# A change to a kernel

A Trainium2 kernel in raw Bass. Each change is traced through the code before it is run; then its result is given, and at the end why.

## The inputs

The reference program's inputs, by name, type and shape:

~~~text
x: float32 [1250, 512]
src: int32 [40000]
dst: int32 [40000]
L0_gnn_Wk: float32 [512, 256]
L0_gnn_bk: float32 [256]
L0_gnn_Wq: float32 [512, 256]
L0_gnn_bq: float32 [256]
L0_gnn_Wv: float32 [512, 256]
L0_gnn_bv: float32 [256]
L0_gnn_Wa: float32 [256, 512]
L0_gnn_ba: float32 [512]
L0_gnn_Wf: float32 [512, 512]
L0_gnn_bf: float32 [512]
L0_mix_Wq: float32 [512, 512]
L0_mix_bq: float32 [512]
L0_mix_Wk: float32 [512, 512]
L0_mix_bk: float32 [512]
L0_mix_Wv: float32 [512, 512]
L0_mix_bv: float32 [512]
L0_mix_Wo: float32 [512, 512]
L0_mix_bo: float32 [512]
L0_ffn_ln1_g: float32 [512]
L0_ffn_ln1_b: float32 [512]
L0_ffn_Wr: float32 [512, 64]
L0_ffn_codebook: float32 [64, 64]
L0_ffn_W1: float32 [64, 512, 256]
L0_ffn_b1: float32 [64, 256]
L0_ffn_W2: float32 [64, 256, 512]
L0_ffn_b2: float32 [64, 512]
L0_ffn_Ws1: float32 [512, 1024]
L0_ffn_bs1: float32 [1024]
L0_ffn_Ws2: float32 [1024, 512]
L0_ffn_bs2: float32 [512]
L0_ffn_ffln_g: float32 [512]
L0_ffn_ffln_b: float32 [512]
L0_ffn_Wf1: float32 [512, 256]
L0_ffn_bf1: float32 [256]
L0_ffn_Wf2: float32 [256, 512]
L0_ffn_bf2: float32 [512]
~~~

## The kernel

This version passes the check below. Parts that the changes do not touch are left out, as marked.

~~~python
from contextlib import ExitStack
import numpy as np
import concourse.bass as bass
from concourse import mybir
F32 = mybir.dt.float32
F32R = mybir.dt.float32r
BF16 = mybir.dt.bfloat16
F16 = mybir.dt.float16
I32 = mybir.dt.int32
U32 = mybir.dt.uint32
ALU = mybir.AluOpType
ACT = mybir.ActivationFunctionType
AX = mybir.AxisListType
N, D, P = 1250, 512, 125
T = N // P
KD = D // 128
EDGES = 40000
EC = EDGES // P
EG = 4
GE = EC // EG
W = 20
NB = 10
CX_DVE = 3
CB = 6
WN = W * NB
SLOTS = 3
HEADS, DK = 8, 32
E, TOPK, DFF, DSH = 64, 2, 256, 1024
R = 64
PAIRS0 = E // 2
NP = 52
NB_MAX = 2 * NP
NOBODY = 1 << 20
CHUNKS = [(0, 500), (500, 500), (1000, 250)]
NQ = 1280
THIRDS = [(0, 416), (416, 416), (832, 418)]
WIDE = 448
SETS = HEADS // 2 * len(THIRDS)
TINY = 1.2e-38
COLS = {}
for _name, _n in (("mbq", 4), ("gbq", 2), ("gbk", 2), ("ba", 4), ("bs1", 8), ("bf1", 2), ("g1", 4),
                  ("b1ln", 4), ("gf", 4), ("bfln", 4)):
    COLS[_name] = (sum(n for _, n in COLS.values()), _n)
NCOLS = sum(n for _, n in COLS.values())
ROWS = {"mbk": 0, "mbv": 1, "mbo": 2, "gbf": 3, "bs2": 4, "bf2": 5, "gbv": 6}
class Turns:
    def __init__(self, *stretches):
        self.place, self.who, self.of = {}, [], []
        for ring, base, plan in stretches:
            first = len(self.who)
            for name, consumers in plan:
                for who in consumers:
                    self.place.setdefault(name, []).append(len(self.who))
                    self.who.append(who)
                    self.of.append((ring, base, first))
    def bank(self, name, i):
        g = self.place[name][i]
        ring, base, first = self.of[g]
        return base + (g - first) % ring
    def before(self, name, i):
        g = self.place[name][i]
        ring, _, first = self.of[g]
        return g - ring if g - ring >= first else None
    def filled(self, name, i):
        return self.place[name][i] + 1
    def read(self, g):
        return self.who[g], self.who[:g + 1].count(self.who[g])
    def group_read(self, name, i):
        return self.read(self.place[name][i])
TURNS = Turns((6, 0, [
# ... lines 71 to 109 left out
RING = 6
YB = 8
NORMS = [(0,), (1,), (2, 3), (4, 5), (6, 7), (8, 9)]
def steps_before():
    after = {"mix_q": [0] * 4 + [1, 2] * 4, "mix_kv": [1, 2, 1, 2, 2, 1, 2, 1, 2, 2] * 2,
             "mix_wo": [2, 1, 2, 1, 2, 1, 2, 1, 2, 2], "gnn_qk": [1] * 12, "gnn_v": [1, 1, 1, 0, 1, 1, 1, 0, 1, 1]}
    table, n = {}, 0
    for name in ("mix_q", "mix_kv", "mix_wo", "gnn_qk", "gnn_v"):
        for i, k in enumerate(after[name]):
            table[name, i] = range(n, n + k)
            n += k
    assert n == GE, n
    return table
STEPS = steps_before()
def parts_beside():
    parts = []
    for c, first in enumerate((8, 8, 12, 16)):
# ... lines 127 to 137 left out
BESIDE = parts_beside()
def at_least(eng, sem, value):
    if not isinstance(value, int) or value > 0:
        eng.wait_ge(sem, value)
def block_kernel(nc, A, out):
    ctx = ExitStack()
    with ctx:
        KB = 1024
        base = nc.sbuf_base + (-nc.sbuf_base) % 64
        def at(name, shape, dt, offset):
            return nc.alloc_sbuf_tensor_at(name, shape, dt, offset=base + int(offset))
        def sem(name):
            return ctx.enter_context(nc.semaphore(name))
        fixed = [0]
        def keep(name, shape, dt):
            size = int(np.prod(shape[1:])) * mybir.dt.size(dt)
            off = fixed[0]
            fixed[0] += size + (-size) % 64
            return at(name, shape, dt, off)
# ... lines 157 to 159 left out
        XR = keep("XR", [P, T, D], F32)
# ... lines 161 to 187 left out
        G = fixed[0]
        def ph(name, shape, dt, kb):
            return at(name, shape, dt, G + kb * KB)
        xs = ph("xs", [P, T, D], F32, 0)
        xn = ph("xn", [P, T, D], F32, 20)
        xnT = ph("xnT", [128, KD, N], F32, 40)
        gW = ph("gW", [128, 3, KD, HEADS * DK], F32, 60)
        mW = ph("mW", [128, 3, KD, D], F32, 72)
        mWo = ph("mWo", [128, KD, D], F32, 72)
        V = ph("V", [P, T, HEADS // 2, 3, DK], F32, 80)
# ... lines 198 to 214 left out
        ends = ph("ends", [P, 2, GE], F32, 104.25)
        key = ph("key", [P, EC], F32, 104.875)
        low = ph("low", [P, EC], F16, 106.125)
        iotaW = ph("iotaW", [P, WN], F16, 106.75)
        iotaL = ph("iotaL", [P, 128, EG], F16, 107.25)
        ohA = ph("ohA", [P, SLOTS, 128, EG], BF16, 108.25)
        ohB = ph("ohB", [P, SLOTS, EG, WN], BF16, 111.25)
        Cx = ph("Cx", [128, NB, N + W], F32, 116)
        C = ph("C", [P, T, NQ], F32, 20)
        aggT = ph("aggT", [128, 2, NQ], F32, 70)
        Kst = ph("Kst", [128, 4, N], F32R, 0)
        Qst = ph("Qst", [128, 4, N + 2], F32R, 96)
        att = ph("att", [P, 3, 2, 420], F32, 116)
        sumsT = ph("sumsT", [128, WIDE], F32, 125.875)
        rden = ph("rden", [128, WIDE], F32, 127.625)
        dens = ph("dens", [128, WIDE // 32], F32, 133.5)
        Wa_s = ph("Wa_s", [128, 2, D], F32, 129.5)
        h1T = ph("h1T", [128, KD, N], F32, 40)
        tf = ph("tf", [P, 2, D], F32, 30)
        W1 = [ph(f"W1_{u}", [128, KD, DFF], F32, 134 + 8 * u) for u in range(4)]
        W2 = [ph(f"W2_{u}", [128, 2, D], F32, 138 + 8 * u) for u in range(4)]
        Wf_s = ph("Wf_s", [128, KD, D], F32, 0)
        yz = ph("yz", [P, T, D], F32, 102)
        HM = ph("HM", [P, T, D], F32, 20)
        hT = ph("hT", [128, KD, N], F32, 60)
# ... lines 240 to 294 left out
        ps = ctx.enter_context(nc.psum_tensor("ps", [128, 8 * 512], F32))
        def bank(b, n, p=128, off=0):
            return ps[0:p, b * 512 + off:b * 512 + off + n]
        def set_of(n):
            i, s = divmod(n, T)
            return i, s, i // 3, *THIRDS[i % 3]
        def scores_of(n, w):
            o = (n % 3) * 1024
            return ps[0:P, o:o + 1024].rearrange("p (j n) -> p j n", j=2)[:, :, 0:w]
        def sums_of(i, p0, n, w):
            return bank(6 + i % 2, w, n + p0)[p0:p0 + n]
        qk_d = nc.dram_tensor("qk_d", [2, 2, 2 * 128, N], F32, kind="Internal").ap()
        z_d = nc.dram_tensor("z_d", [N, D], F32, kind="Internal").ap()
        y_d = nc.dram_tensor("y_d", [N * TOPK, D], F32, kind="Internal").ap()
# ... lines 309 to 324 left out
        feat_q = sem("feat_q")
        qT_made = sem("qT_made")
        tk_made, ek_made, kf_made = sem("tk_made"), sem("ek_made"), sem("kf_made")
        kv_summed, kvb_made = sem("kv_summed"), sem("kvb_made")
        kv_used = sem("kv_used")
        split_made = sem("split_made")
        qk_out = [sem(f"qk_out{i}") for i in range(4)]
        ends_local, ends_made = sem("ends_local"), sem("ends_made")
        cx_zero = sem("cx_zero")
        oh_made, c_sum, c_read = sem("oh_made"), sem("c_sum"), sem("c_read")
        levels_made, cx_made = sem("levels_made"), sem("cx_made")
        s_made, s_exp, att_made, att_used = sem("s_made"), sem("s_exp"), sem("att_made"), sem("att_used")
        head_kept = sem("head_kept")
        st_used = sem("st_used")
        wr_scaled, hT_scaled, hT_scaled2 = sem("wr_scaled"), sem("hT_scaled"), sem("hT_scaled2")
        z_made, z_out = sem("z_made"), sem("z_out")
        gap_made, gap_exp, m_made = sem("gap_made"), sem("gap_exp"), sem("m_made")
        comb_made, slots_made = sem("comb_made"), sem("slots_made")
        blocks_made, base_kept, passed_made, owner_made = sem("blocks_made"), sem("base_kept"), sem("passed_made"), sem("owner_made")
        gat_made = sem("gat_made")
        zg_in = [sem(f"zg_in{u}") for u in range(2)]
        idxg_made, idxs_made = sem("idxg_made"), sem("idxs_made")
        tr_done, tr_read, h_done, h_read = sem("tr_done"), sem("tr_read"), sem("h_done"), sem("h_read")
        x_done, x_read, e_done, e_read = sem("x_done"), sem("x_read"), sem("e_done"), sem("e_read")
        y_out = [sem(f"y_out{u}") for u in range(2)]
# ... lines 350 to 354 left out
        def col(name, i, n=1, p=128):
            o = COLS[name][0] + i
            return cols[0:p, o:o + n]
        def row(name, n=D):
            return rows[0:P, ROWS[name], 0:n]
        PARTS = [(0, 112), (112, P)]
        @blk.sync
        def _(sp):
# ... lines 363 to 382 left out
            for h in range(HEADS):
# ... lines 384 to 388 left out
                for j in range(4):
                    d = h * DK
                    sp.dma_start(Kst[32 * j:32 * j + 32, h % 4, :].bitcast(F32), qk_d[1, j // 2, d:d + DK, :]).then_inc(st_in[h % 4], 16)
                    sp.dma_start(Qst[32 * j:32 * j + 32, h % 4, 0:N].bitcast(F32), qk_d[0, j % 2, d:d + DK, :]).then_inc(st_in[h % 4], 16)
            sp.wait_ge(st_used, 3)
            sp.dma_start(Wf_s[:, :, :], A["Wf"].rearrange("(p k) n -> p k n", k=KD)).then_inc(waf_in, 16)
            sp.wait_ge(att_used, SETS * T)
            sp.dma_start(Ws1_s[:, :, :], A["Ws1"].rearrange("(p k) n -> p k n", k=KD)).then_inc(ws1_in, 16)
            sp.wait_ge(filled, TURNS.filled("gnn_f", 9))
# ... lines 398 to 405 left out
            def owners(g):
                return nc.values_load_multi_w_load_instructions(
                    owner[0:1, 4 * g:4 * g + 4] if isinstance(g, int) else owner[0:1, bass.ds(4 * g, 4)],
                    engines=[mybir.EngineType.SP], min_val=0, max_val=E - 1,
                    skip_runtime_bounds_check_because="an expert's number, held to E - 1 as it is made")[1]
            def first_weights(e, s):
                sp.dma_start(W1[s][:, :, :], A["W1"][bass.ds(e, 1)].rearrange("e (p k) f -> p (e k) f", k=KD)).then_inc(w1_in[s], 16)
            def second_weights(e, s):
                sp.dma_start(W2[s][:, :, :], A["W2"][bass.ds(e, 1)].rearrange("e (p m) n -> p (e m) n", m=2)).then_inc(w2_in[s], 16)
            def group_weights(h):
                e = owners(h + 1)
                for u in range(2):
                    at_least(sp, h_done, 2 * h + u + 1)
                    first_weights(e[2 * u], 2 * u)
                    first_weights(e[2 * u + 1], 2 * u + 1)
                    at_least(sp, e_done, 2 * h + u + 1)
                    second_weights(e[2 * u], 2 * u)
                    second_weights(e[2 * u + 1], 2 * u + 1)
            for h in range(-1, PAIRS0 // 2 - 1):
                group_weights(h)
            H = sp.value_load(last[0:1, 0:1], min_val=PAIRS0 // 2 - 1, max_val=NP // 2 - 1)
# ... lines 427 to 445 left out
        def _(gp):
# ... lines 447 to 463 left out
            nc.gpsimd.partition_all_reduce(ends[:, :, :].rearrange("p a g -> p (a g)"), gm[:, :, :].rearrange("p a g -> p (a g)"),
                                           P, bass.bass_isa.ReduceOp.max)
            gp.drain().then_inc(ends_made, 1)
            gp.wait_ge(act_read, TURNS.group_read("xnT", 8)[1])
            gp.wait_ge(dve_read, TURNS.group_read("xnT", 9)[1])
            nc.gpsimd.memset(vt[:, :, :, 128:129], 1.0)
            gp.drain().then_inc(consts, 1)
            gp.wait_ge(rows_in, 16 * len(ROWS))
            gp.wait_ge(xr_set, T)
            gp.wait_ge(kv_summed, 1)
            for t in range(T):
                nc.gpsimd.tensor_tensor(XR[:, t, :], XR[:, t, :], row("mbo"), ALU.add).then_inc(xr_made, 1)
            for i in range(4):
                gp.wait_ge(split_made, i + 1)
                w, m = i // 2, i % 2
                gp.dma_start(qk_d[w, 0, 128 * m:128 * m + 128, :], qk_hi[:, i % 2, :].bitcast(F32)).then_inc(qk_out[i], 16)
                gp.dma_start(qk_d[w, 1, 128 * m:128 * m + 128, :], qk_lo[:, i % 2, :].bitcast(F32)).then_inc(qk_out[i], 16)
            z_v = z_d.rearrange("(t p) d -> t p d", p=P)
            for t in range(T):
                gp.wait_ge(z_made, t + 1)
                gp.dma_start(z_v[t], yz[:, t, :]).then_inc(z_out, 16)
            nc.gpsimd.iota(iotaE_i[:, :], pattern=[[1, E]], base=0, channel_multiplier=0)
            gp.wait_ge(z_out, 16 * T)
            gp.wait_ge(act_read, TURNS.group_read("hT", 7)[1])
            gp.wait_ge(dve_read, TURNS.group_read("hT", 9)[1])
            nc.gpsimd.iota(toki[:, :, :], pattern=[[1, TOPK], [TOPK * P, T]], base=0, channel_multiplier=TOPK)
            nc.gpsimd.iota(iotaB[:, :], pattern=[[1, NB_MAX]], base=0, channel_multiplier=0,
                           allow_small_or_imprecise_dtypes=True)
            nc.gpsimd.iota(iotaR[:, :], pattern=[[1, 128]], base=0, channel_multiplier=0,
                           allow_small_or_imprecise_dtypes=True)
# ... lines 494 to 513 left out
            def wait_alone(s, value, j):
                gp.wait_ge(s, value)
                nc.gpsimd.tensor_tensor(carry[:, j, :], eps[0:1, :], eps[0:1, :], ALU.add)
            def gather(u, idx):
                gp.indirect_dma_start(out=Zg[:, u, :], out_offset=None, in_=z_d,
                                      in_offset=bass.IndirectOffsetOnAxis(ap=idx, axis=0),
                                      bounds_check=N - 1, oob_is_err=False).then_inc(zg_in[u], 16)
            def scatter(u, idx):
                gp.indirect_dma_start(out=y_d, out_offset=bass.IndirectOffsetOnAxis(ap=idx, axis=0),
                                      in_=eo[:, u, :], in_offset=None,
                                      bounds_check=N * TOPK - 1, oob_is_err=False).then_inc(y_out[u], 16)
# ... lines 525 to 537 left out
            H = gp.value_load(last[0:1, 0:1], min_val=PAIRS0 // 2 - 1, max_val=NP // 2 - 1)
# ... lines 539 to 561 left out
        def _(v):
            V_ = nc.vector
            def reads(name, i):
                v.wait_ge(filled, TURNS.filled(name, i))
            def stats(src, mvt, tiles, made):
                for t in tiles:
                    V_.bn_stats(st[:, t, :], src[:, t, :])
                v.drain()
                for t in tiles:
                    V_.bn_aggr(mvt[:, t, :], st[:, t, :])
                v.drain().then_inc(made, 1)
            def inverse_std(count):
                v.wait_ge(ln_std, count)
                V_.reciprocal(rs[:, :], rs[:, :])
                v.drain()
            def normalise(dst, src, mvt, t):
                return V_.tensor_scalar(dst, src, mvt[:, t, 0:1], rs[:, t:t + 1], ALU.subtract, ALU.mult)
            V_.memset(Cx[:, 0:CX_DVE, :], 0.0)
            def x_stats(i):
                v.wait_ge(x_in[i], 16 * len(PARTS))
                stats(xs, mv, (2 * i, 2 * i + 1), ln_var)
            def x_scales(i):
                v.wait_ge(ln_std, i + 1)
                p = slice(2 * i, 2 * i + 2)
                V_.reciprocal(rs[:, p], rs[:, p])
                v.drain()
                V_.scalar_tensor_tensor(nb[:, p].unsqueeze(2), mv[:, p, 0:1], -1.0, rs[:, p].unsqueeze(2), ALU.mult, ALU.mult)
                V_.tensor_scalar(r1[:, p], rs[:, p], 1.0, None, ALU.add)
                v.drain().then_inc(rs_made, 1)
            def xnT_read(t):
                reads("xnT", t)
                V_.tensor_copy(xnT[:, :, t * P:t * P + P],
                               bank(TURNS.bank("xnT", t), 4 * P).rearrange("p (k n) -> p k n", k=4)).then_inc(dve_read, 1)
            def feature(i):
                c, m = divmod(i, KD)
                o, n = CHUNKS[c]
                v.wait_ge(feat_q, i + 1)
                V_.scalar_tensor_tensor(qT[:, m, o:o + n], eq[:, i % 2, 0:n], 1.0, rq[:, i % 2, 0:n],
                                        ALU.min, ALU.add).then_inc(qT_made, 1)
            for i in range(2):
                x_stats(i)
# ... lines 603 to 645 left out
            def one_hots(s, k):
                V_.tensor_tensor(ohA[:, s, :, :], iotaL[:, :, :], low[:, bass.ds(k, EG)].unsqueeze(1).to_broadcast([P, 128, EG]), ALU.is_equal)
                for j in range(EG):
                    i = V_.tensor_scalar(ohB[:, s, j, :], iotaW[:, :], key[:, bass.ds(k + j, 1)], None, ALU.is_equal)
                i.then_inc(oh_made, 1)
            def add_counts(b, o):
                V_.tensor_tensor(Cx[:, :, bass.ds(o, W)], Cx[:, :, bass.ds(o, W)],
                                 bank(b, WN).rearrange("p (q r) -> p q r", q=NB), ALU.add).then_inc(c_read, 1)
            offsets = []
            def offset(g):
                if g % 8 == 0:
                    offsets.extend(nc.values_load_multi_w_load_instructions(
                        place[0:1, g:g + 8], engines=[mybir.EngineType.DVE], min_val=0, max_val=N,
                        skip_runtime_bounds_check_because="the lowest sender of the group, which is under N")[1])
                return offsets[g]
            def counted_before(name, i, part=slice(None)):
                for g in STEPS[name, i][part]:
                    if g:
                        o = offset(g - 1)
                        v.wait_ge(c_sum, g)
                        if g >= 2:
                            v.wait_ge(c_read, g - 1)
                        add_counts(CB + (g - 1) % 2, o)
                    if g + 2 < GE:
                        one_hots((g + 2) % SLOTS, EG * (g + 2))
# ... lines 671 to 682 left out
            for t in range(T):
# ... lines 684 to 693 left out
                v.wait_ge(ek_made, t + 1)
                V_.scalar_tensor_tensor(kf[:, t % 2, :], ek[:, t % 2, :], 1.0, kf[:, t % 2, :], ALU.min, ALU.add).then_inc(kf_made, 1)
                counted_before("mix_kv", 2 * t + 1, slice(1, None))
            v.wait_ge(kv_summed, 1)
# ... lines 698 to 742 left out
            for t in range(T):
                reads("gnn_v", t)
                V_.tensor_tensor(V[:, t, :, 0:3:2, :], bank(TURNS.bank("gnn_v", t), HEADS * DK, P).rearrange("p (h j d) -> p h j d", j=2, d=DK),
                                 row("gbv", HEADS * DK).rearrange("p (h j d) -> p h j d", j=2, d=DK), ALU.add).then_inc(dve_read, 1)
                counted_before("gnn_v", t)
            o = offset(GE - 1)
# ... lines 749 to 751 left out
            L = v.value_load(levels[0:1, 0:1], min_val=1, max_val=N // W + 1)
            with v.If(L > 1):
                with v.Fori(1, L) as l:
                    v.drain()
                    V_.tensor_scalar(key[:, :], key[:, :], -float(WN), None, ALU.add)
                    V_.tensor_scalar(place_f[:, :], place_f[:, :], float(W), float(N), ALU.add, ALU.min)
                    v.drain()
                    V_.tensor_copy(place[:, :], place_f[:, :])
# ... lines 760 to 764 left out
                        add_counts(CB, o)
                        v.drain()
            v.drain().then_inc(cx_made, 1)
            for u in range(1, 30, 2):
                t, part = divmod(u, 3)
                n = 128 * (4, 4, 2)[part]
                reads("cT", u)
                V_.tensor_copy(C[:, t, 512 * part:512 * part + n], bank(TURNS.bank("cT", u), n, P)).then_inc(dve_read, 1)
            v.drain()
            v.wait_ge(act_read, TURNS.group_read("cT", 28)[1])
            V_.memset(ps[:, 6 * 512:].rearrange("p (b n) -> p b n", b=2)[:, :, THIRDS[2][1]:WIDE], 1.0)
            v.drain()
            def keep_heads(i, step):
                pair, (o, w) = i // 3, THIRDS[i % 3]
                w32 = w + -w % 32
                if step < 2:
                    if step == 0:
                        v.wait_ge(att_used, T * i + T)
                    c = slice(224 * step, (224, w32)[step])
                    V_.transpose(sumsT[:, c], sums_of(i, 0, 128, w32)[:, c])
                elif step == 2:
                    v.drain()
                    V_.tensor_scalar(dens[:, 0:w32 // 32], sumsT[:, 0:w32:32], TINY, None, ALU.add)
                    v.drain()
                    V_.reciprocal(dens[:, 0:w32 // 32], dens[:, 0:w32 // 32])
                elif step < 5:
                    if step == 3:
                        v.drain()
                    c = slice(7 * (step - 3), (7, w32 // 32)[step - 3])
                    V_.transpose(rden[:, 32 * c.start:32 * c.stop].rearrange("p (b q) -> p b q", q=32),
                                 dens[:, c].unsqueeze(2).to_broadcast([128, c.stop - c.start, 32]))
                else:
                    if step == 5:
                        v.drain()
                    j, half = divmod(step - 5, 2)
                    h = 2 * pair + j
                    c = slice(208 * half, (208, w)[half])
                    k = V_.scalar_tensor_tensor(aggT[32 * (h % 4):32 * (h % 4) + 32, h // 4, o + c.start:o + c.stop],
                                                sums_of(i, 96 * j, 32, w)[:, c], 0.0, rden[32 * j + 32:32 * j + 64, c], ALU.max, ALU.mult)
                    if step == 8:
                        k.then_inc(head_kept, 1)
            for n in range(SETS * T):
                i, s, pair, o, w = set_of(n)
                v.wait_ge(s_exp, n + 1)
                if n >= 3:
                    v.wait_ge(att_used, n - 2)
                V_.tensor_tensor(att[:, n % 3, :, 0:w], scores_of(n, w), C[:, s, o:o + w].unsqueeze(1).to_broadcast([P, 2, w]), ALU.mult).then_inc(att_made, 1)
                if i >= 1 and s >= 1:
                    keep_heads(i - 1, s - 1)
            for step in range(9):
                keep_heads(SETS - 1, step)
            def spread(src, mvt, t, made):
                V_.bn_stats(st[:, t, :], src)
                v.drain()
                V_.bn_aggr(mvt[:, t, :], st[:, t, :])
                v.drain().then_inc(made, 1)
            def norm_tile(dst, src, mvt, t, std):
                v.wait_ge(std, t + 1)
                V_.reciprocal(rs[:, t:t + 1], rs[:, t:t + 1])
                v.drain()
                return normalise(dst, src, mvt, t)
            for t in range(T + 1):
                if t < T:
                    reads("gnn_f", t)
                    V_.tensor_tensor(tf[:, t % 2, :], bank(TURNS.bank("gnn_f", t), D, P), row("gbf"), ALU.add).then_inc(dve_read, 1)
                    v.drain()
                    V_.scalar_tensor_tensor(XR[:, t, :], tf[:, t % 2, :], 0.0, XR[:, t, :], ALU.max, ALU.add)
                    v.drain()
                    spread(XR[:, t, :], mv, t, y_var)
# ... lines 834 to 845 left out
            for i in range(2):
# ... lines 847 to 850 left out
                for t in range(5 * i, 5 * i + 5):
                    V_.max(top8[:, t, :], prob[:, t, :])
            v.drain()
            V_.tensor_tensor(sm[:, 2, :].unsqueeze(2), top8[:, :, 1:2], top8[:, :, 0:1], ALU.subtract).then_inc(gap_made, 1)
            for t in range(T):
                V_.max_index(idx8[:, t, :], top8[:, t, :], prob[:, t, :])
# ... lines 857 to 860 left out
            for k, M in ((0, M1), (1, M2)):
                V_.tensor_tensor(M[:, :, :], iotaE[:, :].unsqueeze(1).to_broadcast([P, T, E]),
                                 sm[:, 3 + k, :].unsqueeze(2).to_broadcast([P, T, E]), ALU.is_equal)
            v.drain()
            V_.tensor_tensor(Mb[:, :, :], M1[:, :, :], M2[:, :, :], ALU.add)
# ... lines 866 to 883 left out
            reads("rank", 0)
            V_.tensor_scalar(blkI[:, :], bank(TURNS.bank("rank", 0), P, E), float(R - 1), None, ALU.add).then_inc(dve_read, 1)
            v.drain()
            V_.tensor_single_scalar(blkI[:, :], blkI[:, :], R.bit_length() - 1, ALU.logical_shift_right)
# ... lines 888 to 933 left out
            def shared_sum(t):
                reads("shared", t)
                V_.scalar_tensor_tensor(HM[:, t, :], bank(TURNS.bank("shared", t), D, P), 0.25, row("bs2"), ALU.mult, ALU.add).then_inc(dve_read, 1)
            def rows_turned(p, u):
                v.wait_ge(tr_done, p + 1)
                at_least(v, h_done, p - 1)
                for k in range(KD):
                    i = V_.tensor_scalar(hgT[:, u, k, :], bank(u, 128, 128, k * 128), col("g1", k), col("b1ln", k), ALU.mult, ALU.add)
                i.then_inc(tr_read, 1)
            def hidden_kept(p, u):
                v.wait_ge(h_done, p + 1)
                at_least(v, x_done, p - 1)
                V_.tensor_copy(eh[:, u, :], bank(2, DFF, 128, DFF * u)).then_inc(h_read, 1)
# ... lines 947 to 968 left out
            H = v.value_load(last[0:1, 0:1], min_val=PAIRS0 // 2 - 1, max_val=NP // 2 - 1)
# ... lines 970 to 974 left out
            def output(t):
                reads("f2", t)
                v.wait_ge(xs_made, t + 1)
                if t >= 4:
                    v.wait_ge(out_sent[t % 4], 16 * len(PARTS) * (t // 4))
                V_.tensor_tensor(outS[:, t % 4, :], bank(TURNS.bank("f2", t), D, P), XR[:, t, :], ALU.add).then_inc(dve_read, 1)
            def weighed(tiles, k):
                for t in tiles:
                    if k == 0:
                        v.wait_ge(yt_in[t % YB], 16 * len(PARTS) * (t // YB + 1))
                    i = V_.scalar_tensor_tensor(HM[:, t, :], Yt[:, t % YB, k, :], wtop[:, t, k:k + 1], HM[:, t, :], ALU.mult, ALU.add)
                    if k == 1:
                        i.then_inc(yt_used, 1)
                v.drain()
            def scales(g):
                p = slice(NORMS[g][0], NORMS[g][-1] + 1)
                v.wait_ge(f_std, g + 1)
                V_.reciprocal(rs[:, p], rs[:, p])
                v.drain()
                V_.scalar_tensor_tensor(nb[:, p], mv[:, p, 0], -1.0, rs[:, p], ALU.mult, ALU.mult)
                v.drain().then_inc(rz_made, 1)
# ... lines 996 to 1015 left out
        def _(a):
            S_ = nc.scalar
            def reads(name, i):
                a.wait_ge(filled, TURNS.filled(name, i))
# ... lines 1020 to 1023 left out
            def x_std(i):
                a.wait_ge(ln_var, i + 1)
                S_.activation(rs[:, 2 * i:2 * i + 2].unsqueeze(2), mv[:, 2 * i:2 * i + 2, 1:2], ACT.Sqrt, bias=eps[:, :]).then_inc(ln_std, 1)
            def xnT_read(t):
                reads("xnT", t)
                S_.copy(xnT[:, :, t * P:t * P + P], bank(TURNS.bank("xnT", t), 4 * P).rearrange("p (k n) -> p k n", k=4)).then_inc(act_read, 1)
            def x_norm(i):
                a.wait_ge(rs_made, i + 1)
                for t in (2 * i, 2 * i + 1):
                    S_.activation(xn[:, t, :], xs[:, t, :], ACT.Identity, bias=nb[:, t:t + 1], scale=rs[:, t:t + 1]).then_inc(xn_made, 1)
            def features(i):
                c, m = divmod(i, KD)
                n = CHUNKS[c][1]
                reads("mix_q", i)
                if i >= 2:
                    a.wait_ge(qT_made, i - 1)
                b = bank(TURNS.bank("mix_q", i), n)
                S_.activation(eq[:, i % 2, 0:n], b, ACT.Exp, bias=col("mbq", m))
                S_.activation(rq[:, i % 2, 0:n], b, ACT.Relu, bias=col("mbq", m)).then_inc(act_read, 1)
                a.drain().then_inc(feat_q, 1)
            a.wait_ge(consts, 1)
# ... lines 1045 to 1067 left out
            for t in range(T):
                a.wait_ge(tk_made, t + 1)
                if t >= 2:
                    a.wait_ge(kf_made, t - 1)
                    a.wait_ge(kv_used, t - 1)
                S_.activation(ek[:, t % 2, :], tk[:, t % 2, :], ACT.Exp)
                S_.activation(kf[:, t % 2, :], tk[:, t % 2, :], ACT.Relu).then_inc(ek_made, 1)
            for t in range(T):
                reads("moT", t)
                S_.copy(moT[:, :, t * P:t * P + P], bank(TURNS.bank("moT", t), 4 * P).rearrange("p (k n) -> p k n", k=4)).then_inc(act_read, 1)
            for i in range(4):
                for c, (o, n) in enumerate(CHUNKS):
                    reads("gnn_qk", 3 * i + c)
                    if i >= 2 and c == 0:
                        a.wait_ge(split_made, i - 1)
                    S_.activation(fqk[:, i % 2, o:o + n], bank(TURNS.bank("gnn_qk", 3 * i + c), n), ACT.Identity,
                                  bias=col("gbq" if i < 2 else "gbk", i % 2)).then_inc(act_read, 1)
            for u in range(0, 30, 2):
                t, part = divmod(u, 3)
                n = 128 * (4, 4, 2)[part]
                reads("cT", u)
                S_.copy(C[:, t, 512 * part:512 * part + n], bank(TURNS.bank("cT", u), n, P)).then_inc(act_read, 1)
            for n in range(SETS * T):
                i, s, pair, o, w = set_of(n)
                a.wait_ge(s_made, n + 1)
                b = scores_of(n, w)
                S_.activation(b, b, ACT.Exp, scale=float(DK) ** -0.5).then_inc(s_exp, 1)
            def hidden_agg(c):
                o, n = CHUNKS[c]
                for m in range(KD):
                    i = KD * c + m
                    reads("gnn_a", i)
                    S_.activation(h1T[:, m, o:o + n], bank(TURNS.bank("gnn_a", i), n), ACT.Relu, bias=col("ba", m)).then_inc(act_read, 1)
            hidden_agg(0)
            def std_tile(mvt, t, var, done):
                a.wait_ge(var, t + 1)
                S_.activation(rs[:, t:t + 1], mvt[:, t, 1:2], ACT.Sqrt, bias=eps[:, :]).then_inc(done, 1)
            def both_stds(t):
                a.wait_ge(y_var, t + 1)
                S_.activation(rr[:, t, 0:1], mv[:, t, 1:2], ACT.Sqrt, bias=eps[:, :])
                S_.activation(rr[:, t, 1:2], mv[:, t, 1:2], ACT.Sqrt, bias=eps2[:, :], scale=1.0 + 1e-5).then_inc(y_std, 1)
            def keep_sum(t):
                a.wait_ge(z_made, t + 1)
                S_.activation(XR[:, t, :], XR[:, t, :], ACT.Identity, bias=nb[:, t:t + 1], scale=r1[:, t:t + 1]).then_inc(xy_kept, 1)
            def hT_read(t):
                reads("hT", t)
                S_.copy(hT[:, :, t * P:t * P + P], bank(TURNS.bank("hT", t), KD * P).rearrange("p (k n) -> p k n", k=KD)).then_inc(act_read, 1)
            def rT_read(c):
                o, n = CHUNKS[c]
                reads("rT", c)
                S_.activation(rTs[:, o:o + n], bank(TURNS.bank("rT", c), n, E), ACT.Identity, bias=rb_s[:, :]).then_inc(act_read, 1)
# ... lines 1119 to 1132 left out
            for k in range(KD):
                i = S_.activation(hT[:, k, 0:500], hT[:, k, 0:500], ACT.Identity, bias=col("b1ln", k), scale=col("g1", k))
            i.then_inc(hT_scaled, 1)
            a.wait_ge(gap_made, 1)
            S_.activation(sm[:, 1, :], sm[:, 2, :], ACT.Exp).then_inc(gap_exp, 1)
            def shared_hidden(i):
                c, g = divmod(i, 4)
                if c >= 2 and g == 0:
                    a.wait_ge(filled, TURNS.filled("shared", 2 * c - 3))
                reads("hidden", i)
                for k in range(2):
                    j = S_.activation(hsT[:, c % 2, 2 * g + k, :], bank(TURNS.bank("hidden", i), 250, 128, 250 * k), ACT.Silu, bias=col("bs1", 2 * g + k))
                j.then_inc(act_read, 1)
# ... lines 1146 to 1155 left out
            def hidden_turned(p, u):
                a.wait_ge(x_done, p + 1)
                at_least(a, e_done, p - 1)
                for m in range(2):
                    for j in range(2):
                        i = S_.activation(ehT[:, u, m, R * j:R * j + R], bank(3, R, 128, DFF * u + 128 * m + R * j), ACT.Silu,
                                          bias=b1T[:, m, 2 * p + j:2 * p + j + 1] if isinstance(p, int) else b1T[:, m, bass.ds(2 * p + j, 1)])
                i.then_inc(x_read, 1)
            def result(p, g, u):
                a.wait_ge(e_done, p + 1)
                at_least(a, y_out[u], 16 * g)
                S_.copy(eo[:, u, :], bank(4 + u, D)).then_inc(e_read, 1)
# ... lines 1168 to 1174 left out
            H = a.value_load(last[0:1, 0:1], min_val=PAIRS0 // 2 - 1, max_val=NP // 2 - 1)
# ... lines 1176 to 1182 left out
            def f_read(t):
                reads("fT", t)
                S_.copy(fT[:, :, t * P:t * P + P], bank(TURNS.bank("fT", t), KD * P).rearrange("p (k n) -> p k n", k=KD)).then_inc(act_read, 1)
            def f1_read(c):
                for m in range(2):
                    i = 2 * c + m
                    reads("f1", i)
                    S_.activation(f1T[:, m, 2 * c * P:2 * c * P + 2 * P], bank(TURNS.bank("f1", i), 2 * P), ACT.Silu, bias=bf1F[:, m:m + 1]).then_inc(act_read, 1)
            def table(function, i):
                S_.activation(spare[:, i:i + 1], eps[0:1, :], function)
            def stds(g):
                p = slice(NORMS[g][0], NORMS[g][-1] + 1)
                a.wait_ge(f_var, g + 1)
                S_.activation(rs[:, p], mv[:, p, 1], ACT.Sqrt, bias=eps[:, :]).then_inc(f_std, 1)
            def normed(g):
                a.wait_ge(rz_made, g + 1)
                for t in NORMS[g]:
                    if t >= 4:
                        a.wait_ge(filled, TURNS.filled("fT", t - 4))
                    S_.activation(fz[:, t % 4, :], HM[:, t, :], ACT.Identity, bias=nb[:, t:t + 1], scale=rs[:, t:t + 1]).then_inc(fz_made, 1)
            table(ACT.Sqrt, 1)
            a.wait_ge(f1_folded, 1)
# ... lines 1205 to 1219 left out
        def _(pe):
            MM = nc.tensor.matmul
            def turn(name, i):
                g = TURNS.before(name, i)
                if g is not None:
                    who, count = TURNS.read(g)
                    pe.wait_ge(act_read if who == "act" else dve_read, count)
                return TURNS.bank(name, i)
            def read_by_now(name, i):
                who, count = TURNS.group_read(name, i)
                pe.wait_ge(act_read if who == "act" else dve_read, count)
            def x_transposed(tiles):
                for t in tiles:
                    pe.wait_ge(xn_made, t + 1)
                    b = turn("xnT", t)
                    for k in range(KD):
                        i = nc.tensor.transpose(bank(b, P, 128, k * P), xn[:, t, k:D:KD], ident[0:P, 0:P])
                    i.then_inc(filled, 1)
# ... lines 1238 to 1242 left out
            def counts(s, b):
                for j in range(EG):
                    i = MM(bank(b, WN), ohA[:, s, :, j], ohB[:, s, j, :], start=j == 0, stop=j == EG - 1)
                i.then_inc(c_sum, 1)
            def count_after(name, i):
                for g in STEPS[name, i]:
                    pe.wait_ge(oh_made, g + 1)
                    if g >= 2:
                        pe.wait_ge(c_read, g - 1)
                    counts(g % SLOTS, CB + g % 2)
# ... lines 1253 to 1265 left out
            def sum_kv(t):
                pe.wait_ge(kf_made, t + 1)
                read_by_now("mix_kv", 2 * t + 1)
                for p in range(KD):
                    i = MM(bank(4 + p // 2, 129, 128, (p % 2) * 129), kf[:, t % 2, p * 128:p * 128 + 128], vt[:, t % 2, p, :],
                           start=t == 0 and p % 2 == 0, stop=t == T - 1 and p % 2 == 1, skip_group_check=True)
                i.then_inc(kv_used, 1)
# ... lines 1273 to 1321 left out
            for t in range(T):
                b = turn("gnn_v", t)
                for k in range(KD):
                    i = MM(bank(b, HEADS * DK, P), xnT[:, k, t * P:t * P + P], gW[:, 2, k, :], start=k == 0, stop=k == KD - 1)
                i.then_inc(filled, 1)
                count_after("gnn_v", t)
            pe.wait_ge(levels_made, 1)
            L = pe.value_load(levels[0:1, 0:1], min_val=1, max_val=N // W + 1)
# ... lines 1330 to 1335 left out
            pe.wait_ge(cx_made, 1)
            for u in range(30):
                t, part = divmod(u, 3)
                b = turn("cT", u)
                for j in range((4, 4, 2)[part]):
                    i = nc.tensor.transpose(bank(b, 128, P, 128 * j), Cx[:, 4 * part + j, P * t:P * t + P], ident[:, :])
                i.then_inc(filled, 1)
            for u in range(26, 30):
                read_by_now("cT", u)
            def scores(n):
                i, s, pair, o, w = set_of(n)
                if n >= 3:
                    pe.wait_ge(att_made, n - 2)
                for j in range(2):
                    h = 2 * pair + j
                    if s == 0 and i % 3 == 0:
                        pe.wait_ge(st_in[h % 4], 128 * (h // 4 + 1))
                    k = MM(scores_of(n, w)[:, j, :], Kst[:, h % 4, s * P:s * P + P], Qst[:, h % 4, o:o + w], start=True, stop=True)
                k.then_inc(s_made, 1)
                if s == T - 1 and i % 3 == 2:
                    pe.drain().then_inc(st_used, 1)
            def sums(n):
                i, s, pair, o, w = set_of(n)
                pe.wait_ge(att_made, n + 1)
                if s == 0 and i >= 2:
                    pe.wait_ge(head_kept, i - 1)
                for j in range(2):
                    k = MM(sums_of(i, 64 * j, 64, w), V[:, s, pair, j:j + 2, :], att[:, n % 3, j, 0:w],
                           start=s == 0, stop=s == T - 1, skip_group_check=True)
                k.then_inc(att_used, 1)
            scores(0)
            scores(1)
            for n in range(0, SETS * T, 2):
                for k in (n + 2, n + 3):
                    if k < SETS * T:
                        scores(k)
                sums(n)
                sums(n + 1)
            def z_transposed(tiles):
                for t in tiles:
                    pe.wait_ge(z_made, t + 1)
                    b = turn("hT", t)
                    for k in range(KD):
                        i = nc.tensor.transpose(bank(b, P, 128, k * P), yz[:, t, k:D:KD], ident[0:P, 0:P])
                    i.then_inc(filled, 1)
            pe.wait_ge(head_kept, SETS - 1)
            pe.wait_ge(waf_in, 32)
            for c, (o, n) in enumerate(CHUNKS):
                if c == 1:
                    pe.wait_ge(head_kept, SETS)
                for m in range(KD):
                    b = turn("gnn_a", KD * c + m)
                    for k in range(2):
                        i = MM(bank(b, n), Wa_s[:, k, m:D:KD], aggT[:, k, o:o + n], start=k == 0, stop=k == 1)
                    i.then_inc(filled, 1)
                if c == 2:
# ... lines 1392 to 1400 left out
            def router(c, t):
                o, n = CHUNKS[c]
                read_by_now("hT", t)
                b = turn("rT", c)
                for k in range(KD):
                    i = MM(bank(b, n, E), Wr_s[:, k, :], hT[:, k, o:o + n], start=k == 0, stop=k == KD - 1)
                i.then_inc(filled, 1)
# ... lines 1408 to 1418 left out
            pe.wait_ge(hT_scaled, 1)
            def shared_hidden(i, half):
                c, g = divmod(i, 4)
                if i == 8 and half == 0:
                    pe.wait_ge(hT_scaled2, KD)
                b = turn("hidden", i) if half == 0 else TURNS.bank("hidden", i)
                for k in range(KD):
                    j = MM(bank(b, 250, 128, 250 * half), Ws1_s[:, k, (2 * g + half) * 128:(2 * g + half + 1) * 128],
                           hT[:, k, c * 250:c * 250 + 250], start=k == 0, stop=k == KD - 1)
                if half:
                    j.then_inc(filled, 1)
            def shared_rows(t, third):
                if third == 0:
                    if t == 0:
                        pe.wait_ge(ws2_in, 16)
                    read_by_now("hidden", 4 * (t // 2) + 3)
                    b = turn("shared", t)
                    MM(bank(b, D, P), combT[:, t * P:t * P + P], b2_s[:, :], start=True, stop=False)
                b = TURNS.bank("shared", t)
                for k in ((0, 1), (2, 3, 4), (5, 6, 7))[third]:
                    i = MM(bank(b, D, P), hsT[:, t // 2 % 2, k, (t % 2) * P:(t % 2) * P + P], Ws2_s[:, k, :], start=False, stop=k == DSH // 128 - 1)
                if third == 2:
                    i.then_inc(filled, 1)
            def whole_hidden(i):
                for half in range(2):
                    shared_hidden(i, half)
# ... lines 1445 to 1494 left out
            def transposes(p, g, u):
                pe.wait_ge(zg_in[u], 16 * g + 16)
                at_least(pe, tr_read, p - 1)
                for k in range(KD):
                    i = nc.tensor.transpose(bank(u, 128, 128, k * 128), Zg[:, u, k:D:KD], ident[:, :])
                i.then_inc(tr_done, 1)
            def hidden(p, g, u):
                pe.wait_ge(tr_read, p + 1)
                at_least(pe, h_read, p - 1)
                for j in range(2):
                    pe.wait_ge(w1_in[2 * u + j], 16 * g + 16)
                for k in range(KD):
                    for j in range(2):
                        i = MM(bank(2, DFF, 128, DFF * u)[R * j:R * j + R], hgT[:, u, k, R * j:R * j + R], W1[2 * u + j][:, k, :],
                               start=k == 0, stop=k == KD - 1, skip_group_check=True)
                i.then_inc(h_done, 1)
            def hidden_transposes(p, u):
                pe.wait_ge(h_read, p + 1)
                at_least(pe, x_read, p - 1)
                for m in range(2):
                    i = nc.tensor.transpose(bank(3, 128, 128, DFF * u + 128 * m), eh[:, u, m:DFF:2], ident[:, :])
                i.then_inc(x_done, 1)
            def result(p, g, u):
                pe.wait_ge(x_read, p + 1)
                at_least(pe, e_read, p - 1)
                for j in range(2):
                    pe.wait_ge(w2_in[2 * u + j], 16 * g + 16)
                for m in range(2):
                    for j in range(2):
                        i = MM(bank(4 + u, D)[R * j:R * j + R], ehT[:, u, m, R * j:R * j + R], W2[2 * u + j][:, m, :],
                               start=m == 0, stop=m == 1, skip_group_check=True)
                i.then_inc(e_done, 1)
# ... lines 1527 to 1538 left out
            H = pe.value_load(last[0:1, 0:1], min_val=PAIRS0 // 2 - 1, max_val=NP // 2 - 1)
# ... lines 1540 to 1557 left out
            def f_transposed(c):
                for t in (2 * c, 2 * c + 1):
                    pe.wait_ge(fz_made, t + 1)
                    b = turn("fT", t)
                    for k in range(KD):
                        i = nc.tensor.transpose(bank(b, P, 128, k * P), fz[:, t % 4, k:D:KD], ident[0:P, 0:P])
                    i.then_inc(filled, 1)
            def f1(c):
                read_by_now("fT", 2 * c + 1)
                for m in range(2):
                    b = turn("f1", 2 * c + m)
                    for k in range(KD):
                        i = MM(bank(b, 2 * P), Wf1_s[:, k, m:DFF:2], fT[:, k, 2 * c * P:2 * c * P + 2 * P], start=k == 0, stop=k == KD - 1)
                    i.then_inc(filled, 1)
            def f2(c):
                read_by_now("f1", 2 * c + 1)
                for t in (2 * c, 2 * c + 1):
                    b = turn("f2", t)
                    for k in range(2):
                        i = MM(bank(b, D, P), f1T[:, k, t * P:t * P + P], Wf2_s[:, k, :], start=k == 0, stop=k == 1)
                    i.then_inc(filled, 1)
# ... lines 1579 to 1590 left out
def kernel(**inputs):
# ... lines 1592 to 1594 left out
    def pk(a, k):
        return a.reshape(128, k)
    def kp(a):
        return a.reshape(-1, 128).T
# ... lines 1599 to 1615 left out
    A = {k[3:]: nc.dram_tensor(k, a.shape, mybir.dt.from_np(a.dtype), kind="ExternalInput").ap() for k, a in arrays.items()}
    out = nc.dram_tensor("out_dram", (N, D), F32, kind="ExternalOutput").ap()
# ... lines 1618 to 1621 left out
~~~

## The check

Each version is built for the chip and then run in the instruction-level simulator with its race detector on. The run must end, and the outputs must be finite and agree with the reference within bounds. A version can fail by a data race, a semaphore race, a deadlock, NaN or inf, wrong values, a read of memory that it has not written, or a refusal by the build. The simulator fills memory that was never written with NaN and refuses most reads of bytes that still belong to an earlier tile.

## Change 1, to the kernel above

~~~diff
--- before.py
+++ after.py
@@ -36,6 +36,7 @@
 THIRDS = [(0, 416), (416, 416), (832, 418)]
 WIDE = 448
 SETS = HEADS // 2 * len(THIRDS)
+EB, AB, GP = 4, 5, 3
 TINY = 1.2e-38
 COLS = {}
 for _name, _n in (("mbq", 4), ("gbq", 2), ("gbk", 2), ("ba", 4), ("bs1", 8), ("bf1", 2), ("g1", 4),
@@ -224,7 +225,9 @@
         aggT = ph("aggT", [128, 2, NQ], F32, 70)
         Kst = ph("Kst", [128, 4, N], F32R, 0)
         Qst = ph("Qst", [128, 4, N + 2], F32R, 96)
-        att = ph("att", [P, 3, 2, 420], F32, 116)
+        att = ph("att", [P, AB, 2, 420], F32, 134)
+        es = ph("es", [P, EB, 2, 420], F32, 150.5)
+        numS = ph("numS", [128, 2, WIDE], F32, 116)
         sumsT = ph("sumsT", [128, WIDE], F32, 125.875)
         rden = ph("rden", [128, WIDE], F32, 127.625)
         dens = ph("dens", [128, WIDE // 32], F32, 133.5)
@@ -334,7 +337,7 @@
         oh_made, c_sum, c_read = sem("oh_made"), sem("c_sum"), sem("c_read")
         levels_made, cx_made = sem("levels_made"), sem("cx_made")
         s_made, s_exp, att_made, att_used = sem("s_made"), sem("s_exp"), sem("att_made"), sem("att_used")
-        head_kept = sem("head_kept")
+        head_kept, num_kept, den_read, den_made = sem("head_kept"), sem("num_kept"), sem("den_read"), sem("den_made")
         st_used = sem("st_used")
         wr_scaled, hT_scaled, hT_scaled2 = sem("wr_scaled"), sem("hT_scaled"), sem("hT_scaled2")
         z_made, z_out = sem("z_made"), sem("z_out")
@@ -478,6 +481,15 @@
                 w, m = i // 2, i % 2
                 gp.dma_start(qk_d[w, 0, 128 * m:128 * m + 128, :], qk_hi[:, i % 2, :].bitcast(F32)).then_inc(qk_out[i], 16)
                 gp.dma_start(qk_d[w, 1, 128 * m:128 * m + 128, :], qk_lo[:, i % 2, :].bitcast(F32)).then_inc(qk_out[i], 16)
+            for i in range(SETS):
+                o, w = THIRDS[i % 3]
+                gp.wait_ge(num_kept, 2 * i + 2)
+                gp.wait_ge(den_made, i + 1)
+                for j in range(2):
+                    h = 2 * (i // 3) + j
+                    nc.gpsimd.tensor_tensor(aggT[32 * (h % 4):32 * (h % 4) + 32, h // 4, o:o + w],
+                                            numS[32 * j + 32:32 * j + 64, i % 2, 0:w], rden[32 * j + 32:32 * j + 64, 0:w], ALU.mult)
+                gp.drain().then_inc(head_kept, 1)
             z_v = z_d.rearrange("(t p) d -> t p d", p=P)
             for t in range(T):
                 gp.wait_ge(z_made, t + 1)
@@ -774,45 +786,40 @@
             v.wait_ge(act_read, TURNS.group_read("cT", 28)[1])
             V_.memset(ps[:, 6 * 512:].rearrange("p (b n) -> p b n", b=2)[:, :, THIRDS[2][1]:WIDE], 1.0)
             v.drain()
-            def keep_heads(i, step):
+            def invert(i, step):
                 pair, (o, w) = i // 3, THIRDS[i % 3]
                 w32 = w + -w % 32
                 if step < 2:
                     if step == 0:
                         v.wait_ge(att_used, T * i + T)
                     c = slice(224 * step, (224, w32)[step])
-                    V_.transpose(sumsT[:, c], sums_of(i, 0, 128, w32)[:, c])
+                    k = V_.transpose(sumsT[:, c], sums_of(i, 0, 128, w32)[:, c])
+                    if step == 1:
+                        k.then_inc(den_read, 1)
                 elif step == 2:
                     v.drain()
                     V_.tensor_scalar(dens[:, 0:w32 // 32], sumsT[:, 0:w32:32], TINY, None, ALU.add)
                     v.drain()
                     V_.reciprocal(dens[:, 0:w32 // 32], dens[:, 0:w32 // 32])
-                elif step < 5:
+                else:
                     if step == 3:
                         v.drain()
+                        at_least(v, head_kept, i)
                     c = slice(7 * (step - 3), (7, w32 // 32)[step - 3])
-                    V_.transpose(rden[:, 32 * c.start:32 * c.stop].rearrange("p (b q) -> p b q", q=32),
-                                 dens[:, c].unsqueeze(2).to_broadcast([128, c.stop - c.start, 32]))
-                else:
-                    if step == 5:
-                        v.drain()
-                    j, half = divmod(step - 5, 2)
-                    h = 2 * pair + j
-                    c = slice(208 * half, (208, w)[half])
-                    k = V_.scalar_tensor_tensor(aggT[32 * (h % 4):32 * (h % 4) + 32, h // 4, o + c.start:o + c.stop],
-                                                sums_of(i, 96 * j, 32, w)[:, c], 0.0, rden[32 * j + 32:32 * j + 64, c], ALU.max, ALU.mult)
-                    if step == 8:
-                        k.then_inc(head_kept, 1)
+                    k = V_.transpose(rden[:, 32 * c.start:32 * c.stop].rearrange("p (b q) -> p b q", q=32),
+                                     dens[:, c].unsqueeze(2).to_broadcast([128, c.stop - c.start, 32]))
+                    if step == 4:
+                        k.then_inc(den_made, 1)
             for n in range(SETS * T):
                 i, s, pair, o, w = set_of(n)
                 v.wait_ge(s_exp, n + 1)
-                if n >= 3:
-                    v.wait_ge(att_used, n - 2)
-                V_.tensor_tensor(att[:, n % 3, :, 0:w], scores_of(n, w), C[:, s, o:o + w].unsqueeze(1).to_broadcast([P, 2, w]), ALU.mult).then_inc(att_made, 1)
-                if i >= 1 and s >= 1:
-                    keep_heads(i - 1, s - 1)
-            for step in range(9):
-                keep_heads(SETS - 1, step)
+                if n >= AB:
+                    v.wait_ge(att_used, n - AB + 1)
+                V_.tensor_tensor(att[:, n % AB, :, 0:w], es[:, n % EB, :, 0:w], C[:, s, o:o + w].unsqueeze(1).to_broadcast([P, 2, w]), ALU.mult).then_inc(att_made, 1)
+                if i >= 1 and 3 <= s < 8:
+                    invert(i - 1, s - 3)
+            for step in range(5):
+                invert(SETS - 1, step)
             def spread(src, mvt, t, made):
                 V_.bn_stats(st[:, t, :], src)
                 v.drain()
@@ -1087,11 +1094,22 @@
                 n = 128 * (4, 4, 2)[part]
                 reads("cT", u)
                 S_.copy(C[:, t, 512 * part:512 * part + n], bank(TURNS.bank("cT", u), n, P)).then_inc(act_read, 1)
+            def keep_sums(i, j):
+                o, w = THIRDS[i % 3]
+                if j == 0:
+                    a.wait_ge(att_used, T * i + T)
+                    at_least(a, head_kept, i - 1)
+                S_.activation(numS[32 * j + 32:32 * j + 64, i % 2, 0:w], sums_of(i, 96 * j, 32, w), ACT.Relu).then_inc(num_kept, 1)
             for n in range(SETS * T):
                 i, s, pair, o, w = set_of(n)
                 a.wait_ge(s_made, n + 1)
-                b = scores_of(n, w)
-                S_.activation(b, b, ACT.Exp, scale=float(DK) ** -0.5).then_inc(s_exp, 1)
+                if n >= EB:
+                    a.wait_ge(att_made, n - EB + 1)
+                S_.activation(es[:, n % EB, :, 0:w], scores_of(n, w), ACT.Exp, scale=float(DK) ** -0.5).then_inc(s_exp, 1)
+                if i >= 1 and s in (3, 5):
+                    keep_sums(i - 1, (s - 3) // 2)
+            for j in range(2):
+                keep_sums(SETS - 1, j)
             def hidden_agg(c):
                 o, n = CHUNKS[c]
                 for m in range(KD):
@@ -1345,7 +1363,7 @@
             def scores(n):
                 i, s, pair, o, w = set_of(n)
                 if n >= 3:
-                    pe.wait_ge(att_made, n - 2)
+                    pe.wait_ge(s_exp, n - 2)
                 for j in range(2):
                     h = 2 * pair + j
                     if s == 0 and i % 3 == 0:
@@ -1358,19 +1376,19 @@
                 i, s, pair, o, w = set_of(n)
                 pe.wait_ge(att_made, n + 1)
                 if s == 0 and i >= 2:
-                    pe.wait_ge(head_kept, i - 1)
+                    pe.wait_ge(num_kept, 2 * (i - 1))
+                    pe.wait_ge(den_read, i - 1)
                 for j in range(2):
-                    k = MM(sums_of(i, 64 * j, 64, w), V[:, s, pair, j:j + 2, :], att[:, n % 3, j, 0:w],
+                    k = MM(sums_of(i, 64 * j, 64, w), V[:, s, pair, j:j + 2, :], att[:, n % AB, j, 0:w],
                            start=s == 0, stop=s == T - 1, skip_group_check=True)
                 k.then_inc(att_used, 1)
-            scores(0)
-            scores(1)
-            for n in range(0, SETS * T, 2):
-                for k in (n + 2, n + 3):
-                    if k < SETS * T:
-                        scores(k)
-                sums(n)
-                sums(n + 1)
+            for n in range(GP):
+                scores(n)
+            for first in range(0, SETS * T, GP):
+                for n in range(first + GP, min(first + 2 * GP, SETS * T)):
+                    scores(n)
+                for n in range(first, first + GP):
+                    sums(n)
             def z_transposed(tiles):
                 for t in tiles:
                     pe.wait_ge(z_made, t + 1)
~~~

### Trace

1. Hunks, in order.
- Constants `EB, AB, GP = 4, 5, 3`.
- `att` moves to 134 KiB with 5 slots; new `es` (150.5, 4 slots) and `numS` (116, 2 slots).
- New semaphores `num_kept`, `den_read`, `den_made`.
- GpSimd loop: `aggT = numS * rden`, now the source of `head_kept`.
- Vector: `keep_heads` becomes `invert` (5 steps, at s = 3..7); `att` made from `es`.
- Scalar: Exp writes `es`; `keep_sums` copies banks 6/7 into `numS`.
- PE: `scores` waits `s_exp`; `sums` waits `num_kept`, `den_read`; groups of 3.
Constants: T = 10, SETS = 12, 120 trips; set i uses bank 6 + i % 2.

2. SBUF bytes, from G.
- `att`: 5·2·420·4 = 16800 B from 137216, end 154016; `es` starts at 150.5·1024 = 154112. No overlap.
- `es`: 13440 B, end 167552; `W2[3]` (162 KiB + 4 KiB) ends at 169984, so the top does not grow.
- `numS`: 3584 B, 116 to 119.5 KiB, below `sumsT` at 125.875.
- `Cx`: 10·1270·4 = 50800 B from 116 KiB, end 169584. All three lie inside it. PE last reads `Cx` in the `cT` transposes. Scalar runs `reads("cT", 28)` and then waits `s_made` ≥ 1, incremented by a matmul issued after transpose 29; the Trainium skill, "PSUM — Partial Sum Buffer", states that matmuls complete in program order. Vector runs `reads("cT", 29)` first. Both first writes follow the last `Cx` read.
- `W1`, `W2` (134 to 166 KiB) overlap `att` and `es`. On SP, `sp.wait_ge(att_used, SETS * T)` precedes `first_weights`; `att_used` = 120 follows the last read of `att`, and through `att_made` = 120 the last read of `es`. Closed.

3. Score banks 0–5. `scores(n)` rewrites slot n % 3; the only reader of trip n−3 is now Exp, which raises `s_exp` to n−2. `pe.wait_ge(s_exp, n - 2)`: n = 3 waits 1, n = 119 waits 117. Correct.

4. `es` and `att` rings. Exp n waits `att_made` ≥ n−3: n = 4 rewrites slot 0 after the multiply of trip 0 (count 1). Multiply n waits `s_exp` ≥ n+1 and `att_used` ≥ n−4: n = 5 rewrites slot 0 after `sums(0)`. `sums(n)` waits `att_made` ≥ n+1. Widths 416 and 418 fit 420, and only `0:w` is written and read.

5. Can the groups of 3 lock? PE order: scores 0–2, scores 3–5, sums 0–2, scores 6–8, sums 3–5. scores(5) needs Exp 2: free. sums(2) needs multiply 2: free. scores(8) needs Exp 5, which needs multiply 1: done. sums(5) needs multiply 5, which needs `att_used` ≥ 1: done.
Set boundary, i = 1: Scalar after Exp 13 waits `att_used` ≥ 10, that is sums(9), in the group first = 9: scores 12–14, then sums 9–11. scores(14) needs Exp 11 only; sums(9) needs multiply 9. Both precede the block. i = 2: after Exp 23, needs sums(19); group first = 18: scores 21–23 (Exp 20), sums 18, 19. Reached. i = 3: after Exp 33, needs sums(29); group first = 27: scores 30–32, sums 27–29. Reached.
sums(20) waits `num_kept` ≥ 2 and `den_read` ≥ 1, made at trips 15 and 14. sums(110) waits 20 and 10, made at trips 105 and 104. No cycle.

6. `head_kept` chain. GpSimd set i waits `num_kept` ≥ 2i+2, `den_made` ≥ i+1. `keep_sums(i, 0)` waits `head_kept` ≥ i−1: slot i % 2 was read by GpSimd set i−2, count i−1. `invert(i, 3)` waits `head_kept` ≥ i before rewriting the single `rden`: GpSimd set i−1 done; that set needs `invert(i−1, 4)` and `keep_sums(i−1, 1)`, both earlier. Tail: `head_kept` reaches 12, meeting `pe.wait_ge(head_kept, SETS)`. Each semaphore has one incrementing engine. GpSimd's following `z_made` waits come later in the dataflow, so the inserted loop blocks nothing it needs.

7. Operands. GpSimd touches only SBUF. `numS` and `rden` both start at partition 32j+32; the output starts at 32·(h % 4): h = 0 reads 32–63 and writes 0–31. The removed Vector instruction made this shift on another engine. The Trainium skill's GpSimd reference says each core works on its own 16 partitions for `tensor_tensor`; whether the build refuses an output starting elsewhere, it does not say. The same holds for Scalar reading PSUM partitions 0–31 or 96–127 into `numS` 32–63 or 64–95. This question stays open. `numS[32:64]` and `numS[64:96]` are written before `num_kept` = 2i+2; Relu matches the removed `ALU.max` with 0.0.

8. Two readers of bank 6 + i % 2. Before, only Vector read it after the sums. Now:
- Vector: `V_.transpose(sumsT[:, c], sums_of(i, 0, 128, w32)[:, c])`, partitions 0–127, all four quadrants, after `v.wait_ge(att_used, T * i + T)`.
- Scalar: `S_.activation(numS[...], sums_of(i, 96 * j, 32, w), ACT.Relu)`, quadrant 0 for j = 0, quadrant 3 for j = 1, after `a.wait_ge(att_used, T * i + T)`.
Does anything order them? Set 0, bank 6. Scalar: Exp 13, `keep_sums(0, 0)`, Exp 14, Exp 15, `keep_sums(0, 1)`. Vector: multiply 13, `invert(0, 0)`, multiply 14, `invert(0, 1)`, multiply 15.
- `invert(0, 0)` follows `s_exp` ≥ 14, which covers Exp 13 and not the `keep_sums(0, 0)` after it. Vector never waits on `num_kept`.
- `keep_sums(0, 0)` follows `s_made` ≥ 14, `att_made` ≥ 10, `att_used` ≥ 10 and `head_kept` ≥ −1 (skipped). Scalar never waits on `den_read`. `s_made` ≥ 14 comes from scores(13), before which PE waited at most `att_made` ≥ 9.
So `keep_sums(0, 0)` and `invert(0, 0)` are unordered, both on bank 6, quadrant 0, columns 0–223 in common. Both are released within one instruction of Exp 13.
- `keep_sums(0, 1)` follows Exp 15, which waited `att_made` ≥ 12 only; `invert(0, 1)` comes after multiply 14. Unordered as well, on quadrant 3.
The PSUM page cited in step 2 states that ScalarE and VectorE on one bank and quadrant raise a collision even when both only read, and that colliding readers get wrong data. This is raw Bass, so only the written waits guard the bank. The suspicion holds, first at trip 13, and again for every set and in the tail.

9. PE rewrite of the bank. sums(20) starts bank 6 again after `num_kept` ≥ 2 and `den_read` ≥ 1, covering both readers of set 0. After the loop, `gnn_a` c = 0 waits `head_kept` ≥ 11 as before; its banks come from `TURNS`, whose plan is left out.

10. Weighing. Rings, byte ranges and counts close in steps 2 to 6, with no deadlock. The fault shown by the printed lines is step 8: unordered Scalar and Vector reads of one PSUM bank and quadrant, lacking an order on every schedule. A refusal of the partition-shifted operands in step 7 would come earlier, but no printed line or stated rule establishes it. A pass would need the detector to let two reads of one bank through. The forecast is a PSUM bank conflict on bank 6 near trip 13.

Verdict before the run: it fails with a data race (chance of passing: 27 in 100).

### Result

The version failed with a data race.

~~~text
PsumBankConflict: PSUM bank conflict (core 0): DVE READ(ps) and the earlier Activation READ(ps) both use PSUM bank 6, partitions 0-31, and nothing orders them: the earlier instruction is Activation instruction #122 and engine DVE is only synchronized with Activation instructions through #121.
Prior Instruction I-4790 : ACT Activation wait:S[att_used]>=10 out=[dt.float32@numS_117_set+28672:[[896, 32], [1, 416]]] in=[dt.float32@ps_set+3072:[[4096, 32], [1, 416]], 0, 1, 0] func=ActivationFunctionType.Relu  update:S[num_kept]++1
Current Instruction I-3302 : DVE StreamTranspose wait:S[att_used]>=10 out=[dt.float32@sumsT_118_set:[[448, 128], [1, 224]]] in=[dt.float32@ps_set+3072:[[4096, 128], [1, 224]]] 
~~~

## Trying a fix

Step 8 found this: DVE's `invert(0, 0)` transpose and Activation's `keep_sums(0, 0)` Relu, instruction #122, both wait only `att_used` ≥ 10 and read bank 6, partitions 0-31. Scalar must wait for `den_read`; its copies must move later, since that count follows multiply 14.

~~~diff
--- before.py
+++ after.py
@@ -1099,4 +1099,5 @@
                 if j == 0:
                     a.wait_ge(att_used, T * i + T)
+                    a.wait_ge(den_read, i + 1)
                     at_least(a, head_kept, i - 1)
                 S_.activation(numS[32 * j + 32:32 * j + 64, i % 2, 0:w], sums_of(i, 96 * j, 32, w), ACT.Relu).then_inc(num_kept, 1)
@@ -1107,6 +1108,6 @@
                     a.wait_ge(att_made, n - EB + 1)
                 S_.activation(es[:, n % EB, :, 0:w], scores_of(n, w), ACT.Exp, scale=float(DK) ** -0.5).then_inc(s_exp, 1)
-                if i >= 1 and s in (3, 5):
-                    keep_sums(i - 1, (s - 3) // 2)
+                if i >= 1 and s in (5, 7):
+                    keep_sums(i - 1, (s - 5) // 2)
             for j in range(2):
                 keep_sums(SETS - 1, j)
~~~

Both Relu reads now follow both transposes in every set and in the tail. The new wait after Exp 15 needs multiply 14 and sums(9), neither of which needs a later Exp, so no cycle forms. The pair of copies ends at trip 17, before sums(20) needs `num_kept` ≥ 2. The remaining risk is a fault hidden behind the first, in left-out buffers or the shifted Pool operands. Chance of passing: 85 in 100.

The patched version passed the check.

The run confirms the order of both readers and that moving the copies leaves no deadlock; the patched version was not run on a chip. It cures the fault, giving up Relu copies at s = 3 and 5 beside the transposes. "Both wait only `att_used` ≥ 10" omits `s_exp` ≥ 14 before the transpose, and `s_made` ≥ 14 and `att_made` ≥ 10 before the Relu; none of these orders the pair. "Scalar must wait for `den_read`" is too strong: `v.wait_ge(num_kept, 2 * i + 2)` at step 0 of `invert` could order the pair instead, with the copies left where they were. Once Scalar does wait, the move is needed: at s = 3 the wait would come before Exp 14, which multiply 14 needs. No other printed place needs mending.

## Why change 1 failed

The rule comes from the Trainium skill, "PSUM — Partial Sum Buffer": ScalarE and VectorE on one bank and quadrant collide even when both only read. If the two overlap on a chip, the page gives a `PSUM_COLLISION` error and wrong data for the readers (not run). In the passing kernel Vector alone read the sums, and PE's rewrite of the bank waited `head_kept`.

The trace in hindsight. The forecast was right, and step 8 decided it. One detail there is not supported: "Both are released within one instruction of Exp 13". Both also wait for sums(9), which PE issues after scores 12–14; the missing order is unaffected. Step 7's open doubt is settled for the build and simulator: the patched version keeps the partition-shifted Scalar and GpSimd operands and passed; the chip is not run. Step 2 could not see the allocations left out, and it passed over the printed `yz` (102 to 122 KiB), which overlaps `numS`; the patched version keeps both places. Step 9 left the `gnn_a` banks to the unprinted `TURNS` plan.

To carry over. When a raw Bass change splits the reading of a PSUM result between ScalarE and VectorE, check that a semaphore orders the two readers against each other per bank and 32-partition quadrant. A shared wait on the producing matmul orders each reader after PE, not after the other reader.
